# A change to a kernel

A Trainium2 kernel in Tile for eight cores. Each change is traced through the code before it is run; then its result is given, and at the end why.

## The inputs

From the reference program:

~~~python
kernel_name = 'mk_seq_postln_d1_jaxref_r4_e660eb'
~~~

The reference program's inputs, by name, type and shape, before any split over the cores:

~~~text
L0_attn_x: bfloat16 [4, 1024, 256]
L0_attn_norm_scale: bfloat16 [256]
L0_attn_w_in: bfloat16 [256, 1024]
L0_attn_conv_w: bfloat16 [4, 1, 512]
L0_attn_conv_b: bfloat16 [512]
L0_attn_A_log: bfloat16 [512, 16]
L0_attn_D: bfloat16 [512]
L0_attn_w_xproj: bfloat16 [512, 48]
L0_attn_w_dt: bfloat16 [16, 512]
L0_attn_b_dt: bfloat16 [512]
L0_attn_w_out: bfloat16 [512, 256]
L0_ffn_norm_weight: bfloat16 [256]
L0_ffn_router_w: bfloat16 [8, 256]
L0_ffn_sw1: bfloat16 [256, 1024]
L0_ffn_sb1: bfloat16 [1024]
L0_ffn_sw2: bfloat16 [1024, 256]
L0_ffn_sb2: bfloat16 [256]
L0_ffn_ew1: bfloat16 [8, 256, 1024]
L0_ffn_eb1: bfloat16 [8, 1024]
L0_ffn_ew2: bfloat16 [8, 1024, 256]
L0_ffn_eb2: bfloat16 [8, 256]
~~~

## The kernel

This version passes the check below.

~~~python
import concourse.tile as tile
import concourse.bass as bass
from concourse import mybir
from concourse.kernels.custom_comms.mesh import (
    tile_mesh_allgather_device,
    tile_mesh_alltoall_device,
)
BF = mybir.dt.bfloat16
F32 = mybir.dt.float32
FR = mybir.dt.float32r
A = mybir.AluOpType
F = mybir.ActivationFunctionType
GROUPS = [list(range(8))]
T = 256
NCH = 4
def input_shard_spec():
    return {
        "L0_attn_A_log": ("core_a", None),
        "L0_attn_D": ("core_a",),
        "L0_attn_b_dt": ("core_a",),
        "L0_attn_w_dt": (None, "core_a"),
    }
def kernel(tc, ins, outs):
    nc = tc.nc
    V, S, G, PE = nc.vector, nc.scalar, nc.gpsimd, nc.tensor
    P = lambda n: ins["L0_attn_" + n].ap()
    Q = lambda n: ins["L0_ffn_" + n].ap()
    out = outs[0]
    pid = nc.sync.partition_id()
    b = nc.sync.snap(pid % 4)
    h = nc.sync.snap(pid // 4)
    hoff = nc.sync.snap(h * 256)
    ooff = nc.sync.snap(256 - h * 256)
    import contextlib
    with contextlib.ExitStack() as st:
        pool = lambda name, bufs, **k: st.enter_context(tc.tile_pool(name=name, bufs=bufs, **k))
        cst = pool("cst", 1)
        dram = pool("dram", 2, space=bass.MemoryType.DRAM)
        ps = pool("ps", 1, space=bass.MemoryType.PSUM)
        sb = pool("sb", 2)
        frcm = tc.tile_pool(name="frp", bufs=2)
        frp = frcm.__enter__()
        dma = nc.sync.dma_start
        x_sb = frp.tile([128, 8, 256], BF, name="x_sb", bufs=1)
        xv = P("x")[bass.ds(b, 1), :, :].rearrange("o (n p) d -> p (o n) d", p=128)
        dma(out=x_sb[:, 0:2, :], in_=xv[:, 0:2, :])
        w_in = P("w_in").rearrange("(k p) c -> p k c", p=128)
        win_sb = frp.tile([128, 2, 768], BF, name="win_sb", bufs=1)
        dma(out=win_sb[:, :, 0:256], in_=w_in[:, :, bass.ds(hoff, 256)])
        dma(out=win_sb[:, :, 256:512], in_=w_in[:, :, bass.ds(ooff, 256)])
        cw = P("conv_w").rearrange("k o c -> o k c")
        cwb = frp.tile([128, 4, 512], BF, name="cwb", bufs=1)
        dma(out=cwb[:, :, 0:256], in_=cw[:, :, bass.ds(hoff, 256)].broadcast_to([128, 4, 256]))
        dma(out=cwb[:, :, 256:512], in_=cw[:, :, bass.ds(ooff, 256)].broadcast_to([128, 4, 256]))
        col = lambda ap: ap.rearrange("(k p) -> p k", p=128)
        ns_bf = frp.tile([128, 2], BF, name="ns_bf", bufs=1)
        dma(out=ns_bf[:], in_=col(P("norm_scale")))
        cb_bf = frp.tile([128, 4], BF, name="cb_bf", bufs=1)
        dma(out=cb_bf[:, 0:2], in_=col(P("conv_b")[bass.ds(hoff, 256)]))
        dma(out=cb_bf[:, 2:4], in_=col(P("conv_b")[bass.ds(ooff, 256)]))
        wx_bf = frp.tile([128, 4, 48], BF, name="wx_bf", bufs=1)
        wxp = P("w_xproj")
        dma(out=wx_bf[:, 0:2, :], in_=wxp[bass.ds(hoff, 256), :].rearrange("(k p) n -> p k n", p=128))
        dma(out=wx_bf[:, 2:4, :], in_=wxp[bass.ds(ooff, 256), :].rearrange("(k p) n -> p k n", p=128))
        wdt_bf = frp.tile([16, 256], BF, name="wdt_bf", bufs=1)
        dma(out=wdt_bf[:], in_=P("w_dt"))
        bdt_bf = frp.tile([128, 2], BF, name="bdt_bf", bufs=1)
        dma(out=bdt_bf[:], in_=col(P("b_dt")))
        alog_bf = frp.tile([128, 2, 16], BF, name="alog_bf", bufs=1)
        dma(out=alog_bf[:], in_=P("A_log").rearrange("(k p) n -> p k n", p=128))
        d_bf = frp.tile([128, 2], BF, name="d_bf", bufs=1)
        dma(out=d_bf[:], in_=col(P("D")))
        dma(out=win_sb[:, :, 512:768], in_=w_in[:, :, bass.ds(nc.sync.snap(hoff + 512), 256)])
        dma(out=x_sb[:, 2:8, :], in_=xv[:, 2:8, :])
        wout_bf = frp.tile([128, 4, 256], BF, name="wout_bf", bufs=1)
        dma(out=wout_bf[:], in_=P("w_out").rearrange("(k p) d -> p k d", p=128))
        x_own = cst.tile([128, NCH, 256], BF, name="x_own")
        for bb in range(4):
            dma(
                out=x_own[32 * bb : 32 * bb + 32, :, :],
                in_=P("x")[bb].rearrange("(j r i) d -> r i j d", j=NCH, r=8)[bass.ds(pid, 1)].rearrange("o i j d -> (o i) j d"),
            )
        nw_bf = frp.tile([128, 2], BF, name="nw_bf", bufs=1)
        dma(out=nw_bf[:], in_=col(Q("norm_weight")))
        rw_bf = frp.tile([128, 2, 8], BF, name="rw_bf", bufs=1)
        for k in range(2):
            dma(out=rw_bf[:, k, :], in_=Q("router_w")[:, 128 * k : 128 * k + 128].rearrange("e p -> p e"))
        b1_bf = frp.tile([128, 9, 8], BF, name="b1_bf", bufs=1)
        dma(out=b1_bf[:, 0, :], in_=Q("sb1").rearrange("(m p) -> p m", p=128))
        for e in range(8):
            dma(out=b1_bf[:, 1 + e, :], in_=Q("eb1")[e].rearrange("(m p) -> p m", p=128))
        b2_bf = cst.tile([9, 256], BF, name="b2_bf")
        dma(out=b2_bf[0:8, :], in_=Q("eb2"))
        dma(out=b2_bf[8:9, :], in_=Q("sb2")[None, :])
        identf = cst.tile([128, 128], F32, name="identf")
        G.memset(identf[:], 1.0)
        G.affine_select(out=identf[:], in_=identf[:], compare_op=A.is_equal, fill=0.0, base=0, pattern=[[-1, 128]], channel_multiplier=1)
        ident = cst.tile([128, 128], FR, name="ident")
        V.tensor_copy(ident[:], identf[:])
        neghalf = cst.tile([128, 8], F32, name="neghalf")
        G.memset(neghalf[:], -0.5)
        iota8 = cst.tile([128, 8], F32, name="iota8")
        G.iota(iota8[:], pattern=[[1, 8]], base=0, channel_multiplier=0, allow_small_or_imprecise_dtypes=True)
        def f32of(src, shape, name, eng=G, dt=F32):
            t = cst.tile(shape, dt, name=name)
            eng.tensor_copy(t[:], src[:])
            return t
        ns = f32of(ns_bf, [128, 2], "ns")
        hnT = frp.tile([128, 2, 3 + 1024], FR, name="hnT", bufs=1)
        zero = cst.tile([128, 8], F32, name="zero")
        G.memset(zero[:], 0.0)
        for k in range(2):
            G.tensor_copy(hnT[:, k, 0:3], zero[:, 0:3])
        ss = cst.tile([128, 8], F32, name="ss")
        rr = cst.tile([128, 8], F32, name="rr")
        def rms(j0, j1):
            for i in range(j0, j1):
                sq = frp.tile([128, 256], F32, name="sqf")
                V.tensor_tensor(sq[:], x_sb[:, i, :], x_sb[:, i, :], A.mult)
                V.reduce_sum(ss[:, i : i + 1], sq[:], axis=mybir.AxisListType.X)
            n = j1 - j0
            G.tensor_scalar(ss[:, j0:j1], ss[:, j0:j1], 1.0 / 256, 1e-5, A.mult, A.add)
            G.tensor_tensor(rr[:, j0:j1], ss[:, j0:j1], neghalf[:, 0:n], A.pow)
            for i in range(j0, j1):
                hn = frp.tile([128, 256], FR, name="hn")
                V.tensor_scalar(hn[:], x_sb[:, i, :], rr[:, i : i + 1], None, A.mult)
                pt = ps.tile([128, 2, 128], F32, name="fr", tag="fr", bufs=2)
                for k in range(2):
                    PE.matmul(pt[:, k, :], hn[:, 128 * k : 128 * k + 128], ident[:], start=True, stop=True)
                for k in range(2):
                    S.activation(hnT[:, k, 3 + 128 * i : 3 + 128 * i + 128], pt[:, k, :], F.Copy, scale=ns[:, k : k + 1])
        rms(0, 2)
        wk = frp.tile([128, 2, 4, 512], FR, name="wk", bufs=1)
        for hh in range(2):
            for k in range(2):
                sl = slice(256 * hh, 256 * hh + 256)
                eng = V if k == 0 else G
                eng.tensor_tensor(wk[:, k, :, sl], win_sb[:, k, None, sl].broadcast_to([128, 4, 256]), cwb[:, :, sl], A.mult)
        wres = frp.tile([128, 2, 256], FR, name="wres", bufs=1)
        G.tensor_copy(wres[:], win_sb[:, :, 512:768])
        cb = f32of(cb_bf, [128, 4], "cb")
        wx = f32of(wx_bf, [128, 4, 48], "wx", dt=FR)
        wdt = f32of(wdt_bf, [16, 256], "wdt", dt=FR)
        bdt = f32of(bdt_bf, [128, 2], "bdt")
        an = cst.tile([128, 2, 16], F32, name="an")
        S.activation(an[:], alog_bf[:], F.Exp)
        G.tensor_scalar(an[:], an[:], -1.0, 0.0, A.mult, A.add)
        df = f32of(d_bf, [128, 2], "df")
        diagD = cst.tile([128, 2, 128], FR, name="diagD")
        for k in range(2):
            G.tensor_scalar(diagD[:, k, :], identf[:], df[:, k : k + 1], 1.0, A.mult, A.mult)
        carry = [[cst.tile([128, 16], F32, name=f"carry{p}{g}") for g in range(2)] for p in range(2)]
        L = {}
        def conv(j):
            r = {}
            t0 = j * T
            xs = sb.tile([128, 4, T], FR, name="xs", bufs=3)
            for g in range(4):
                pc = ps.tile([128, T], F32, name="fr", tag="fr", bufs=2)
                i = 0
                for k in range(2):
                    for tap in range(4):
                        PE.matmul(pc[:], wk[:, k, tap, 128 * g : 128 * g + 128], hnT[:, k, t0 + tap : t0 + tap + T], start=i == 0, stop=i == 7)
                        i += 1
                S.activation(xs[:, g, :], pc[:], F.Silu, bias=cb[:, g : g + 1])
            res = sb.tile([128, 2, T], BF if False else F32, name="res", bufs=3)
            pc = ps.tile([128, 2, T], F32, name="fr", tag="fr", bufs=2)
            for g in range(2):
                for k in range(2):
                    PE.matmul(pc[:, g, :], wres[:, k, 128 * g : 128 * g + 128], hnT[:, k, t0 + 3 : t0 + 3 + T], start=k == 0, stop=k == 1)
            S.activation(res[:], pc[:], F.Silu)
            return xs, res
        def proj(xs):
            pp = ps.tile([48, T], F32, name="fr", tag="fr", bufs=2)
            for g in range(4):
                PE.matmul(pp[:], wx[:, g, :], xs[:, g, :], start=g == 0, stop=g == 3)
            pr = sb.tile([48, T], FR, name="pr", bufs=2)
            V.tensor_copy(pr[:], pp[:])
            pb = ps.tile([128, 2, 16], F32, name="fr", tag="fr", bufs=2)
            for tb in range(2):
                for g in range(4):
                    PE.matmul(pb[:, tb, :], xs[:, g, 128 * tb : 128 * tb + 128], wx[:, g, 16:32], start=g == 0, stop=g == 3)
            bT = sb.tile([128, 2, 16], F32, name="bT", bufs=3)
            V.tensor_copy(bT[:], pb[:])
            cd = dram.tile([16, T], F32, name="cd", bufs=4)
            nc.sync.dma_start(out=cd[:], in_=pr[32:48, :].bitcast(F32))
            return pr, bT, cd
        def delta(pr):
            pd = ps.tile([128, 2, T], F32, name="fr", tag="fr", bufs=2)
            for g in range(2):
                PE.matmul(pd[:, g, :], wdt[:, 128 * g : 128 * g + 128], pr[0:16, :], start=True, stop=True)
            dl = sb.tile([128, 2, T], F32, name="dl", bufs=3)
            for g in range(2):
                S.activation(dl[:, g, :], pd[:, g, :], F.Softplus, bias=bdt[:, g : g + 1])
            return dl
        def ufront(xs, dl):
            u = sb.tile([128, 2, T], FR, name="u", bufs=1)
            V.tensor_tensor(u[:], dl[:], xs[:, 0:2, :].bitcast(F32), A.mult)
            pu = ps.tile([128, 2, 2, 128], F32, name="fr", tag="fr", bufs=2)
            for tb in range(2):
                for g in range(2):
                    PE.matmul(pu[:, tb, g, :], u[:, g, 128 * tb : 128 * tb + 128], ident[:], start=True, stop=True)
            uT = sb.tile([128, 2, 2, 128], FR, name="uT", bufs=2)
            S.activation(uT[:], pu[:], F.Copy)
            return uT
        def mkdiag(bT, tb, n0):
            dg = sb.tile([128, 4, 128], FR, name="dg", bufs=6)
            V.tensor_tensor(dg[:], identf[:, None, :].broadcast_to([128, 4, 128]), bT[:, tb, n0 : n0 + 4, None].broadcast_to([128, 4, 128]), A.mult)
            return dg
        wout = f32of(wout_bf, [128, 4, 256], "wout", dt=FR)
        nw = f32of(nw_bf, [128, 2], "nw")
        rw = f32of(rw_bf, [128, 2, 8], "rw", dt=FR)
        b1 = f32of(b1_bf, [128, 9, 8], "b1")
        def layernorm(src, dst, eps, dst2=None):
            stt = L["late"].tile([128, 6], F32, name="bst", bufs=2)
            V.bn_stats(stt[:], src[:])
            mv = L["late"].tile([128, 2], F32, name="bmv", bufs=2)
            V.bn_aggr(mv[:], stt[:])
            ve = L["late"].tile([128, 1], F32, name="bve", bufs=2)
            G.tensor_scalar(ve[:], mv[:, 1:2], 1.0, eps, A.mult, A.add)
            rs = L["late"].tile([128, 1], F32, name="brs", bufs=2)
            G.tensor_tensor(rs[:], ve[:], neghalf[:, 0:1], A.pow)
            V.tensor_scalar(dst[:], src[:], mv[:, 0:1], rs[:], A.subtract, A.mult)
        def ffn_start(j, recv):
            s = {}
            po = ps.tile([128, 256], F32, name="po", tag="po", bufs=1)
            rv = recv[:].rearrange("p g (h b) i -> p h g (b i)", h=2)
            for hh in range(2):
                for g in range(2):
                    PE.matmul(po[:], rv[:, hh, g, :], wout[:, 2 * hh + g, :], start=hh + g == 0, stop=hh + g == 2)
            y1 = L["late"].tile([128, 256], F32, name="y1", bufs=2)
            V.scalar_tensor_tensor(y1[:], x_own[:, j, :], 2.0, po[:], A.mult, A.add)
            x1 = L["late"].tile([128, 256], F32, name="x1", bufs=2)
            layernorm(y1, x1, 1e-5)
            sq = L["late"].tile([128, 256], F32, name="sq")
            V.tensor_tensor(sq[:], x1[:], x1[:], A.mult)
            sv = L["late"].tile([128, 1], F32, name="sv")
            V.reduce_sum(sv[:], sq[:], axis=mybir.AxisListType.X)
            sv2 = L["late"].tile([128, 1], F32, name="sv2")
            G.tensor_scalar(sv2[:], sv[:], 1.0 / 256, 1e-8, A.mult, A.add)
            rs = L["late"].tile([128, 1], F32, name="rs2")
            G.tensor_tensor(rs[:], sv2[:], neghalf[:, 0:1], A.pow)
            nm = L["late"].tile([128, 256], FR, name="nm", bufs=2)
            V.tensor_scalar(nm[:], x1[:], rs[:], None, A.mult)
            pt = ps.tile([128, 2, 128], F32, name="fr", tag="fr", bufs=2)
            for k in range(2):
                PE.matmul(pt[:, k, :], nm[:, 128 * k : 128 * k + 128], ident[:], start=True, stop=True)
            nmr = L["late"].tile([128, 2, 128], FR, name="nmr", bufs=2)
            nmb = L["late"].tile([128, 2, 128], BF, name="nmb", bufs=2)
            for k in range(2):
                S.activation(nmr[:, k, :], pt[:, k, :], F.Copy, scale=nw[:, k : k + 1])
            G.tensor_copy(nmb[:], nmr[:].bitcast(F32))
            pl = ps.tile([128, 8], F32, name="fr", tag="fr", bufs=2)
            for k in range(2):
                PE.matmul(pl[:], nmr[:, k, :], rw[:, k, :], start=k == 0, stop=k == 1)
            lg = L["late"].tile([128, 8], F32, name="lg")
            V.tensor_scalar(lg[:], pl[:], -1.0, 85.0, A.mult, A.min)
            S.activation(lg[:], lg[:], F.Exp)
            pr1 = L["late"].tile([128, 8], F32, name="pr1")
            V.tensor_scalar(pr1[:], lg[:], 1.0, None, A.add)
            prb = L["late"].tile([128, 8], F32, name="prb")
            V.reciprocal(prb[:], pr1[:])
            m8 = L["late"].tile([128, 8], F32, name="m8")
            i8 = L["late"].tile([128, 8], mybir.dt.uint32, name="i8")
            V.max(m8[:], prb[:])
            V.max_index(i8[:], m8[:], prb[:])
            i8f = L["late"].tile([128, 2], F32, name="i8f")
            V.tensor_copy(i8f[:], i8[:, 0:2])
            dn = L["late"].tile([128, 1], F32, name="dn")
            V.tensor_scalar(dn[:], m8[:, 0:1], m8[:, 1:2], 1e-6, A.add, A.add)
            rd = L["late"].tile([128, 1], F32, name="rd")
            V.reciprocal(rd[:], dn[:])
            mk = L["late"].tile([128, 8], F32, name="mk")
            V.tensor_scalar(mk[:], iota8[:], i8f[:, 0:1], None, A.is_equal)
            mk2 = L["late"].tile([128, 8], F32, name="mk2")
            V.scalar_tensor_tensor(mk2[:], iota8[:], i8f[:, 1:2], mk[:], A.is_equal, A.add)
            wg = L["late"].tile([128, 9], F32, name="wg", bufs=2)
            V.scalar_tensor_tensor(wg[:, 0:8], prb[:], rd[:], mk2[:], A.mult, A.mult)
            V.memset(wg[:, 8:9], 1.0)
            wgr = L["late"].tile([128, 10], FR, name="wgr", bufs=2)
            V.tensor_copy(wgr[:, 0:9], wg[:])
            pw = ps.tile([9, 128], F32, name="fr", tag="fr", bufs=2)
            PE.matmul(pw[:], wgr[:, 0:9], ident[:], start=True, stop=True)
            wT = L["late"].tile([9, 128], BF, name="wT")
            V.tensor_copy(wT[:], pw[:])
            pb2 = ps.tile([128, 256], F32, name="po", tag="po", bufs=1)
            PE.matmul(pb2[:], wT[:], b2_bf[:], start=True, stop=True)
            acc = L["late"].tile([128, 256], F32, name="acc", bufs=3)
            V.tensor_tensor(acc[:], x1[:], pb2[:], A.add)
            return dict(nmb=nmb, wg=wg, acc=acc)
        def ffn_expert(s, e):
            nmb = s["nmb"]
            hT = L["late"].tile([128, 8, 128], BF, name="hT", bufs=2)
            be = 0 if e == 8 else 1 + e
            for m0 in range(0, 8, 4):
                ph = ps.tile([128, 4, 128], F32, name="ph", tag="ph", bufs=1)
                for m in range(m0, m0 + 4):
                    for k in range(2):
                        PE.matmul(ph[:, m - m0, :], L["w1"][e][:, k, 128 * m : 128 * m + 128], nmb[:, k, :], start=k == 0, stop=k == 1)
                for m in range(m0, m0 + 4):
                    S.activation(hT[:, m, :], ph[:, m - m0, :], F.Relu, bias=b1[:, be, m : m + 1])
            po = ps.tile([128, 256], F32, name="po", tag="po", bufs=1)
            for m in range(8):
                PE.matmul(po[:], hT[:, m, :], L["w2"][e][:, m, :], start=m == 0, stop=m == 7)
            acc2 = L["late"].tile([128, 256], F32, name="acc", bufs=3)
            V.scalar_tensor_tensor(acc2[:], po[:], s["wg"][:, e : e + 1], s["acc"][:], A.mult, A.add)
            s["acc"] = acc2
        def ffn_end(j, s):
            ob = L["late"].tile([128, 256], BF, name="ob", bufs=2)
            layernorm(s["acc"], ob, 1e-5)
            every = L["late"].tile([128, 8, 256], BF, name="every", bufs=1)
            tile_mesh_allgather_device(tc, every[:], ob[:], "R P F -> S P R F", replica_groups=GROUPS)
            for bb in range(4):
                nc.sync.dma_start(
                    out=out[bb, T * j : T * j + T, :].rearrange("(r i) d -> i r d", r=8),
                    in_=every[32 * bb : 32 * bb + 32, :, :],
                )
        def quad(j, g, n0, c):
            ab = []
            for n in range(n0, n0 + 4):
                a = sb.tile([128, T], F32, name="a", bufs=8)
                S.activation(a[:], c["dl"][:, g, :], F.Exp, scale=an[:, g, n : n + 1])
                ab.append(a)
            ubs = []
            for m in range(2):
                ub = ps.tile([128, 2, T], F32, name="ub", tag="ub", bufs=2)
                for tb in range(2):
                    PE.matmul(
                        ub[:, :, 128 * tb : 128 * tb + 128],
                        c["uT"][:, tb, g, :],
                        c["dg"][tb][:, 2 * m : 2 * m + 2, :],
                        start=True, stop=True,
                    )
                ubs.append(ub)
            ht = sb.tile([128, 4, T], F32, name="ht", bufs=2)
            for n in range(4):
                init = 0.0 if j == 0 else carry[(j - 1) % 2][g][:, n0 + n : n0 + n + 1]
                V.tensor_tensor_scan(ht[:, n, :], ab[n][:], ubs[n // 2][:, n % 2, :], init, A.mult, A.add)
            if j < NCH - 1:
                V.tensor_copy(carry[j % 2][g][:, n0 : n0 + 4], ht[:, :, T - 1])
            hc = sb.tile([128, 4, T], FR, name="hc", bufs=2)
            G.tensor_tensor(hc[:], ht[:], c["cb"][:], A.mult)
            for n in range(4):
                PE.matmul(c["y"][g][:], ident[:], hc[:, n, :], start=False, stop=n0 + n == 15)
        def bcast(cd, n0):
            t = sb.tile([128, 4, T], F32, name="cbc", bufs=3)
            nc.sync.dma_start(out=t[:], in_=cd[n0 : n0 + 4, :][None].broadcast_to([128, 4, T]))
            return t
        def gate(j, g, c, osend):
            V.tensor_tensor(
                osend[:, :, g, :],
                c["y"][g][:].rearrange("p (s i) -> p s i", s=8),
                c["res"][:, g, :].rearrange("p (s i) -> p s i", s=8),
                A.mult,
            )
        xs0, res0 = conv(0)
        pr0, bT0, cd0 = proj(xs0)
        dl0 = delta(pr0)
        front = {0: dict(xs=xs0, res=res0, dl=dl0, bT=bT0, cd=cd0)}
        rms(2, 8)
        ffn = None
        for j in range(NCH):
            c = front[j]
            c["uT"] = ufront(c["xs"], c["dl"])
            osend = sb.tile([128, 8, 2, 32], FR, name="osend", bufs=1)
            c["y"] = {}
            step = 0
            for g in range(2):
                c["y"][g] = ps.tile([128, T], F32, name="y", tag="y", bufs=2)
                PE.matmul(c["y"][g][:], diagD[:, g, :], c["xs"][:, g, :], start=True, stop=False)
            for n0 in range(0, 16, 4):
                c["cb"] = bcast(c["cd"], n0)
                c["dg"] = [mkdiag(c["bT"], tb, n0) for tb in range(2)]
                for g in range(2):
                    quad(j, g, n0, c)
                    if ffn is not None:
                        ffn_expert(ffn, step)
                        if step == 7:
                            ffn_expert(ffn, 8)
                            ffn_end(j - 1, ffn)
                    if j == 0 and step == 3:
                        for jj in range(1, NCH):
                            xs, res = conv(jj)
                            front[jj] = dict(xs=xs, res=res)
                        for jj in range(1, NCH):
                            pr, bT, cd = proj(front[jj]["xs"])
                            front[jj].update(pr=pr, bT=bT, cd=cd)
                            front[jj]["dl"] = delta(pr)
                        frcm.__exit__(None, None, None)
                        L["late"] = st.enter_context(tc.tile_pool(name="late", bufs=2, reuse_waits="tile"))
                        L["w1"] = []
                        L["w2"] = []
                        for e in range(9):
                            t1 = L["late"].tile([128, 2, 1024], BF, name=f"w1_{e}", bufs=1)
                            s1 = Q("sw1") if e == 8 else Q("ew1")[e]
                            dma(out=t1[:], in_=s1.rearrange("(k p) n -> p k n", p=128))
                            t2 = L["late"].tile([128, 8, 256], BF, name=f"w2_{e}", bufs=1)
                            s2 = Q("sw2") if e == 8 else Q("ew2")[e]
                            dma(out=t2[:], in_=s2.rearrange("(k p) n -> p k n", p=128))
                            L["w1"].append(t1)
                            L["w2"].append(t2)
                    step += 1
            for g in range(2):
                gate(j, g, c, osend)
            recv = sb.tile([128, 2, 8, 32], FR, name="recv", bufs=1)
            tile_mesh_alltoall_device(tc, recv[:], osend[:], "R p S g i -> S p g R i", replica_groups=GROUPS)
            ffn = ffn_start(j, recv)
        for e in range(9):
            ffn_expert(ffn, e)
        ffn_end(NCH - 1, ffn)
~~~

## The check

Each version is built for the chip and then run in the instruction-level simulator with its race detector on. The run must end, and the outputs must be finite and agree with the reference within bounds. A version can fail by a data race, a semaphore race, a deadlock, NaN or inf, wrong values, a read of memory that it has not written, or a refusal by the build. The simulator fills memory that was never written with NaN and refuses most reads of bytes that still belong to an earlier tile. Tile gives a tile its slot at its first write; tiles of one tag take their slots in the order in which the code first writes them, while other ready work may be reordered; a deadlock over slots is found when the kernel is built.

## Change 1, to the kernel above

~~~diff
--- before.py
+++ after.py
@@ -293,12 +293,15 @@
             hT = L["late"].tile([128, 8, 128], BF, name="hT", bufs=2)
             be = 0 if e == 8 else 1 + e
             for m0 in range(0, 8, 4):
-                ph = ps.tile([128, 4, 128], F32, name="ph", tag="ph", bufs=1)
+                ph = ps.tile([128, 4, 128], F32, name="ph", tag="ph", bufs=2)
                 for m in range(m0, m0 + 4):
                     for k in range(2):
                         PE.matmul(ph[:, m - m0, :], L["w1"][e][:, k, 128 * m : 128 * m + 128], nmb[:, k, :], start=k == 0, stop=k == 1)
                 for m in range(m0, m0 + 4):
-                    S.activation(hT[:, m, :], ph[:, m - m0, :], F.Relu, bias=b1[:, be, m : m + 1])
+                    if m % 4 == 3:
+                        V.tensor_scalar(hT[:, m, :], ph[:, m - m0, :], b1[:, be, m : m + 1], 0.0, A.add, A.max)
+                    else:
+                        S.activation(hT[:, m, :], ph[:, m - m0, :], F.Relu, bias=b1[:, be, m : m + 1])
             po = ps.tile([128, 256], F32, name="po", tag="po", bufs=1)
             for m in range(8):
                 PE.matmul(po[:], hT[:, m, :], L["w2"][e][:, m, :], start=m == 0, stop=m == 7)
@@ -341,7 +344,7 @@
             hc = sb.tile([128, 4, T], FR, name="hc", bufs=2)
             G.tensor_tensor(hc[:], ht[:], c["cb"][:], A.mult)
             for n in range(4):
-                PE.matmul(c["y"][g][:], ident[:], hc[:, n, :], start=False, stop=n0 + n == 15)
+                PE.matmul(c["y"][:, g, :], ident[:], hc[:, n, :], start=False, stop=n0 + n == 15, skip_group_check=True)
         def bcast(cd, n0):
             t = sb.tile([128, 4, T], F32, name="cbc", bufs=3)
             nc.sync.dma_start(out=t[:], in_=cd[n0 : n0 + 4, :][None].broadcast_to([128, 4, T]))
@@ -349,62 +352,73 @@
         def gate(j, g, c, osend):
             V.tensor_tensor(
                 osend[:, :, g, :],
-                c["y"][g][:].rearrange("p (s i) -> p s i", s=8),
+                c["y"][:, g, :].rearrange("p (s i) -> p s i", s=8),
                 c["res"][:, g, :].rearrange("p (s i) -> p s i", s=8),
                 A.mult,
             )
+        fifo = []
+        gstep = [0]
+        def drain(maxn):
+            n = 0
+            while fifo and fifo[0][0] <= gstep[0] and n < maxn:
+                fifo.pop(0)[1]()
+                n += 1
+        def push_ffn(j, recv):
+            s = {}
+            now = gstep[0]
+            fifo.append((now + 1, lambda: s.update(ffn_start(j, recv))))
+            for e in range(9):
+                fifo.append((now + 3, lambda e=e: ffn_expert(s, e)))
+            fifo.append((now + 3, lambda: ffn_end(j, s)))
+        def phase_b():
+            for jj in range(1, NCH):
+                xs, res = conv(jj)
+                front[jj] = dict(xs=xs, res=res)
+            for jj in range(1, NCH):
+                pr, bT, cd = proj(front[jj]["xs"])
+                front[jj].update(pr=pr, bT=bT, cd=cd)
+                front[jj]["dl"] = delta(pr)
+            frcm.__exit__(None, None, None)
+            L["late"] = st.enter_context(tc.tile_pool(name="late", bufs=2, reuse_waits="tile"))
+            L["w1"] = []
+            L["w2"] = []
+            for e in range(9):
+                t1 = L["late"].tile([128, 2, 1024], BF, name=f"w1_{e}", bufs=1)
+                s1 = Q("sw1") if e == 8 else Q("ew1")[e]
+                dma(out=t1[:], in_=s1.rearrange("(k p) n -> p k n", p=128))
+                t2 = L["late"].tile([128, 8, 256], BF, name=f"w2_{e}", bufs=1)
+                s2 = Q("sw2") if e == 8 else Q("ew2")[e]
+                dma(out=t2[:], in_=s2.rearrange("(k p) n -> p k n", p=128))
+                L["w1"].append(t1)
+                L["w2"].append(t2)
+        st.enter_context(tc.manual_schedule(engines={mybir.EngineType.Activation}))
         xs0, res0 = conv(0)
         pr0, bT0, cd0 = proj(xs0)
         dl0 = delta(pr0)
         front = {0: dict(xs=xs0, res=res0, dl=dl0, bT=bT0, cd=cd0)}
+        front[0]["uT"] = ufront(xs0, dl0)
         rms(2, 8)
-        ffn = None
         for j in range(NCH):
             c = front[j]
-            c["uT"] = ufront(c["xs"], c["dl"])
+            if j:
+                c["uT"] = ufront(c["xs"], c["dl"])
             osend = sb.tile([128, 8, 2, 32], FR, name="osend", bufs=1)
-            c["y"] = {}
-            step = 0
+            c["y"] = ps.tile([128, 2, T], F32, name="y", tag="y", bufs=1)
             for g in range(2):
-                c["y"][g] = ps.tile([128, T], F32, name="y", tag="y", bufs=2)
-                PE.matmul(c["y"][g][:], diagD[:, g, :], c["xs"][:, g, :], start=True, stop=False)
+                PE.matmul(c["y"][:, g, :], diagD[:, g, :], c["xs"][:, g, :], start=g == 0, stop=False, skip_group_check=True)
             for n0 in range(0, 16, 4):
                 c["cb"] = bcast(c["cd"], n0)
                 c["dg"] = [mkdiag(c["bT"], tb, n0) for tb in range(2)]
                 for g in range(2):
                     quad(j, g, n0, c)
-                    if ffn is not None:
-                        ffn_expert(ffn, step)
-                        if step == 7:
-                            ffn_expert(ffn, 8)
-                            ffn_end(j - 1, ffn)
-                    if j == 0 and step == 3:
-                        for jj in range(1, NCH):
-                            xs, res = conv(jj)
-                            front[jj] = dict(xs=xs, res=res)
-                        for jj in range(1, NCH):
-                            pr, bT, cd = proj(front[jj]["xs"])
-                            front[jj].update(pr=pr, bT=bT, cd=cd)
-                            front[jj]["dl"] = delta(pr)
-                        frcm.__exit__(None, None, None)
-                        L["late"] = st.enter_context(tc.tile_pool(name="late", bufs=2, reuse_waits="tile"))
-                        L["w1"] = []
-                        L["w2"] = []
-                        for e in range(9):
-                            t1 = L["late"].tile([128, 2, 1024], BF, name=f"w1_{e}", bufs=1)
-                            s1 = Q("sw1") if e == 8 else Q("ew1")[e]
-                            dma(out=t1[:], in_=s1.rearrange("(k p) n -> p k n", p=128))
-                            t2 = L["late"].tile([128, 8, 256], BF, name=f"w2_{e}", bufs=1)
-                            s2 = Q("sw2") if e == 8 else Q("ew2")[e]
-                            dma(out=t2[:], in_=s2.rearrange("(k p) n -> p k n", p=128))
-                            L["w1"].append(t1)
-                            L["w2"].append(t2)
-                    step += 1
+                    drain(2 if len(fifo) > 9 else 1)
+                    if j == 0 and n0 == 4 and g == 0:
+                        phase_b()
+                    gstep[0] += 1
             for g in range(2):
                 gate(j, g, c, osend)
             recv = sb.tile([128, 2, 8, 32], FR, name="recv", bufs=1)
             tile_mesh_alltoall_device(tc, recv[:], osend[:], "R p S g i -> S p g R i", replica_groups=GROUPS)
-            ffn = ffn_start(j, recv)
-        for e in range(9):
-            ffn_expert(ffn, e)
-        ffn_end(NCH - 1, ffn)
+            push_ffn(j, recv)
+        gstep[0] += 100
+        drain(1000)
~~~

### Trace

1. The hunks in order:
 - `ph` goes from `bufs=1` to `bufs=2`, and every fourth relu moves from `S.activation` to `V.tensor_scalar` (reads PSUM `ph` and SBUF `b1`, writes `hT`).
 - `quad` and `gate` address `c["y"][:, g, :]`, with `skip_group_check=True`.
 - `fifo`, `gstep`, `drain`, `push_ffn` and `phase_b` are added.
 - `tc.manual_schedule(engines={mybir.EngineType.Activation})` is entered before `conv(0)`.
 - `ufront(xs0, dl0)` is hoisted ahead of `rms(2, 8)`.
 - `y` becomes one `[128, 2, T]` tile with `bufs=1`, and `start` is set for g=0 only.
 - `phase_b` runs at `n0 == 4 and g == 0` (step 2), where its body ran at step 3.
 - FFN pieces are drained from the queue, with a final `drain(1000)`.

2. PSUM banks. Before: fr 2, po 1, ph 1, ub 2, y 2, total 8. After: fr 2, po 1, ph 2, ub 2, y 1, total 8. The new `y` holds 2 × 256 × 4 = 2048 bytes, exactly one bank. `ph` holds 4 × 128 × 4 = 2048 bytes. The space closes.

3. The moved relu computes (ph + b1) and then max 0. `b1` is an F32 SBUF tile, so `b1[:, be, m : m + 1]` is a legal per-partition scalar. There is one PSUM tensor input, and the bf16 output goes to SBUF, so the narrow PSUM write rule does not apply. For m=3, Vector reads the same bank that Activation reads for m=0..2. The Trainium skill's PSUM page says even two reads collide, so an order is required. Both reads are of the same tile `ph`, and Tile serializes same-bank pairs of two engines within a tensor. No collision.

4. Does the shared `y` bank lose a partial sum? The g=0 diagonal matmul has `start=True` and clears the bits of the whole bank. The g=1 matmul has `start=g == 0`, false, so it finds clear bits in columns 256..511 and overwrites them. All `quad` matmuls have `start=False` and add. This is the form the skill's PSUM page allows: the first flag only on the first matmul in the bank, with disjoint columns. It needs g=0 to be issued before g=1. They are adjacent in the trace, and two TensorE instructions on one bank of one tile keep queue order. The values close.

5. `y` with one slot: the next chunk's g=0 matmul waits for both `gate` reads of the previous chunk. Those are Vector work written earlier and need nothing from the next chunk. There is no cycle here.

6. FFN queue by hand. After j=0, gstep=8. The push gives start at 9 and nine experts plus end at 11, 11 entries. At gstep 8 nothing runs, 9 runs `ffn_start(0)`, 10 nothing. At 11 the length is 10, so two run. At 12..15 one runs each, leaving 4. The push at gstep 16 makes 15 entries. Gstep 16 and 17 take two each, finishing chunk 0 with `ffn_end(0)`. Gstep 18 runs `ffn_start(1)`, 19 runs two, 20..23 one each, leaving 4 again. So `recv` (`bufs=1`) is read by `ffn_start(j)` before the exchange of chunk j+1 is written. `s` and `j` are local to each `push_ffn` call, and `e=e` binds the expert, so no closure picks up a wrong value. The tail `gstep[0] += 100; drain(1000)` empties the queue. `L["late"]` exists from step 2 of j=0, before any entry runs.

7. Hoisted `ufront`: it reads `xs0` and `dl0`, both written just before. `u` has one slot and `uT` two. `if j:` skips the duplicate for j=0. Closed.

8. `manual_schedule` on Activation. Its implementation is not printed. Its name and argument say that this engine's instructions keep the order in which the code writes them, while the other engines are still reordered. Does every Activation instruction then find its slot freed by work that does not sit behind it on that queue? Tiles first written by Activation are `xs`, `res`, `dl`, `uT`, `a`, `hnT`, `nmr` and `hT`.

9. `xs`, `bufs=3`: `xs0` is followed by three tiles from `phase_b`, four in all. `xs3` needs the slot of `xs0`. Readers of `xs0` are `proj`, `ufront` and the two diagonal matmuls, all written before `phase_b`. It frees. Closed.

10. `res`, `bufs=3`: `res0` comes from `conv(0)`, `res1` and `res2` from `conv(1)` and `conv(2)`. `conv(3)` does `S.activation(res[:], pc[:], F.Silu)` into a fourth tile and must wait for `res0` to be released. The last reader of `res0` is `gate(0, 1, c, osend)` with `c["res"][:, g, :]`, written after the n0 loop of j=0.

11. What does that gate need? It needs the complete `y`, so all eight quads of j=0. `phase_b` runs after only quads (n0=0,g=0), (0,1) and (4,0) have been traced. The other five each begin with `S.activation(a[:], c["dl"][:, g, :], F.Exp, ...)` on Activation, written after `phase_b`. The chain is: Silu of `res3` waits for `gate(0)`, which waits for the matmuls and scans of quads 4..8, which wait for their Exps. With Activation in program order, those Exps wait behind the Silu of `res3`. That is a cycle.

12. Did the version before close it? There Activation was free to be reordered. The later Exps need `a` slots, `dl0` and `an`, and none of the `fr` banks, so they could overtake the blocked Silu. The gate ran and `res3` followed. The line that allowed this order is gone now.

13. `dl`, `bufs=3`, shows the same fault again. `delta(3)` writes a fourth `dl` by `S.activation(dl[:, g, :], ..., F.Softplus, ...)`. It needs `dl0` released, yet `dl0` is read by the Exps of the later j=0 quads, which sit behind it. No diff line raises either count. `bT` also has three slots and four tiles, but it is written by Vector, which is not pinned, so it can wait alone.

14. Weighing. Banks, flags, operands, the queue and its closures close. The cycle in step 11 does not depend on timing: four `res` tiles in three slots, with the oldest released only by work behind the waiting Activation instruction. It is met at the first `phase_b`, when slots are assigned at build. The one reservation is that `manual_schedule` might hold order less strictly than its name says; in that case nothing else found here fails. The forecast is a deadlock.

Verdict before the run: it deadlocks (chance of passing: 17 in 100).

### Result

The version deadlocked.

~~~text
concourse.bass_interp.DeadlockException: Deadlock detected!
Tile ub_779 (needed by I-780, InstMatmult from kernel.py::331) is waiting for a slot of tag 'ub' (without tag= or offset=, a tile's tag is its name) of pool 'ps' (bufs=2); all of that tag's slots are held by ub_747, ub_750.
Tile y_901 (needed by I-902, InstMatmult from kernel.py::408) is waiting for a slot of tag 'y' (without tag= or offset=, a tile's tag is its name) of pool 'ps' (bufs=1); all of that tag's slots are held by y_384.
Tile res_614 (needed by I-620, InstActivation from kernel.py::171) is waiting for a slot of tag 'res' (without tag= or offset=, a tile's tag is its name) of pool 'sb' (bufs=3); all of that tag's slots are held by res_279, res_518, res_566.
Tile fr_647 (needed by I-648, InstMatmult from kernel.py::176) is waiting for a slot of tag 'fr' (without tag= or offset=, a tile's tag is its name) of pool 'ps' (bufs=2); all of that tag's slots are held by fr_615, fr_641.
Tile dg_1036 (needed by I-1037, InstTensorTensor from kernel.py::208) is waiting for a slot of tag 'dg' (without tag= or offset=, a tile's tag is its name) of pool 'sb' (bufs=6); all of that tag's slots are held by dg_767, dg_769, dg_825, dg_827, dg_906, dg_908.
Tile cbc_904 (needed by I-905, InstDMACopy from kernel.py::350) is waiting for a slot of tag 'cbc' (without tag= or offset=, a tile's tag is its name) of pool 'sb' (bufs=3); all of that tag's slots are held by cbc_445, cbc_765, cbc_823.
If the tiles on a line above must be live at the same time, raise bufs= for their tag or give some of them another tag.
Core 0, ins I-645, InstActivation from kernel.py::194 deadlocked waiting for instruction I-620, InstActivation from kernel.py::171 to start in instruction I-645
Core 0, ins I-646, InstActivation from kernel.py::194 deadlocked waiting for instruction I-645, InstActivation from kernel.py::194 to start in instruction I-646
[cut]
~~~

## Trying a fix

Steps 10, 11 and 13 found it: I-620, from line 171, waits for `res_614` while `res_279`, `res_518` and `res_566` hold the slots. I-645 and I-646, from line 194, queue behind I-620. `dl` repeats it one call later, so both tags need four slots.

~~~diff
--- before.py
+++ after.py
@@ -164,5 +164,5 @@
                         i += 1
                 S.activation(xs[:, g, :], pc[:], F.Silu, bias=cb[:, g : g + 1])
-            res = sb.tile([128, 2, T], BF if False else F32, name="res", bufs=3)
+            res = sb.tile([128, 2, T], BF if False else F32, name="res", bufs=4)
             pc = ps.tile([128, 2, T], F32, name="fr", tag="fr", bufs=2)
             for g in range(2):
@@ -190,5 +190,5 @@
             for g in range(2):
                 PE.matmul(pd[:, g, :], wdt[:, 128 * g : 128 * g + 128], pr[0:16, :], start=True, stop=True)
-            dl = sb.tile([128, 2, T], F32, name="dl", bufs=3)
+            dl = sb.tile([128, 2, T], F32, name="dl", bufs=4)
             for g in range(2):
                 S.activation(dl[:, g, :], pd[:, g, :], F.Softplus, bias=bdt[:, g : g + 1])
~~~

Four tiles of each tag now fit, so no Silu or Softplus in `phase_b` waits for later Exps. The two slots add 4 KiB per partition; counting `cst`, `sb` and `late` gives about 196.5 of 208 KiB. The fourth `bT` still waits, on Vector, but holds only one `fr` bank, leaving the other for `delta(3)`. The `nmr` and `hT` writes wait only for earlier work. Buffers inside the collectives and a hidden race remain as risks. Chance of passing: 83 in 100.

The patched version passed the check.

The run confirms that four `res` and four `dl` slots clear the deadlock, with `bT` left at three; the patched version was not run on a chip. It cures the fault, keeps the whole change and gives up 4 KiB per partition. No run tested the `dl` line alone. "one call later" is false: after `conv(3)` come `proj` and `delta` of chunks 1 and 2, then `proj`, before `delta(3)` asks for the fourth `dl`.

## Why change 1 failed

The rule comes from the message: `I-645` waits for `I-620` "to start". Both are Activation instructions, so under `tc.manual_schedule(engines={mybir.EngineType.Activation})` a later one may not pass an earlier one. `I-645` is a Softplus in `delta`; that the Exps of the later j=0 quads, which close the cycle, also stand behind `I-620` follows from the order of the code, not from a printed line. The passing kernel at the top has the same three `res` slots and four tiles. It pinned no engine, so the Exps could pass the blocked Silu.

On a chip. The build stops while the instructions are being ordered, so no program exists and nothing reaches a chip.

The trace in hindsight. Steps 10 and 11 decided it. Step 8 is false in one entry: "Tiles first written by Activation are ... `hnT`". `G.tensor_copy(hnT[:, k, 0:3], zero[:, 0:3])` writes it first. The list also leaves out `an`, which `S.activation(an[:], alog_bf[:], F.Exp)` writes first. The outcome depends on neither. Step 12 is false where it says "The line that allowed this order is gone now": no removed line allowed it; the added `tc.manual_schedule` line forbids it. Step 8 also inferred the meaning of `manual_schedule` from its name. The wait of `I-645` on `I-620` settles that, and with it the reservation in step 14. The second fault, `dl` in step 13, stands behind `res` and is not in the printed message; it rests on the code, since no run had `res` at four and `dl` at three. The bank sum of 8 and the queue counts of step 6 recount correctly. That `bT` "can wait alone" in step 13 is borne out: the patched version passed with `bT` at `bufs=3`.

To carry over. When a change pins an engine to program order, compare tiles with slots for each tag that engine writes, and for each tag that the inputs of its instructions pass through, whichever engine writes it. Where tiles outnumber slots, check that no use of the tile which must give up its slot needs anything written later on the pinned engine than the instruction that waits there.
